# Quantised graph-convolution layer with layer norms and a conditional attention branch

A Trainium2 kernel in raw Bass, and a series of changes to it. Each change is traced through the code, then its result is given.

The kernel works on 16 row tiles held in `x_sb`, since `x_loads` has the six entries that `load_x(0)` to `load_x(5)` issue. In the first loop the scalar engine runs `relu1`, the vector engine quantises each tile into `h_i`, the tensor engine transposes it through `psT`, and `support` multiplies the copy in `h_qT` by the quantised weight. The adjacency matrix arrives in chunks in `raw`, is split into `hi` and `lo`, and is multiplied by `sup` in `aggregate_first` and `aggregate`, after which a second normalisation leads to the stores. Each engine has its own instruction stream, and counting semaphores order every handover and every reuse of a slot. A flag computed from the adjacency values selects a further attention branch.

## The inputs

The reference program's inputs, by name, type and shape:

~~~text
x: float32 [2048, 512]
adj: float32 [2048, 2048]
L0_gnn_adj_scaling_factor: float32 []
L0_gnn_weight: float32 [512, 512]
L0_gnn_wgt_alpha: float32 []
L0_gnn_act_alpha: float32 []
L0_gnn_act_alpha2: float32 []
L1_gnn_rel_pair_index: int32 [10000, 2]
L1_gnn_Wq: float32 [512, 512]
L1_gnn_bq: float32 [512]
L1_gnn_Wk: float32 [512, 512]
L1_gnn_bk: float32 [512]
~~~

## The kernel

This version passes the check below. Parts that the changes do not touch are left out, as marked.

~~~python
from contextlib import ExitStack
import concourse.bass as bass
from concourse import mybir
ALU = mybir.AluOpType
ACT = mybir.ActivationFunctionType
AX_X = mybir.AxisListType.X
F32 = mybir.dt.float32
F32R = mybir.dt.float32r
BF16 = mybir.dt.bfloat16
U8 = mybir.dt.uint8
I16 = mybir.dt.int16
I32 = mybir.dt.int32
P = 128
EPS = 1e-5
ACT_LEVELS = 15.0
WGT_LEVELS = 7.0
BELOW_ONE = 1.0 - 2.0**-24
S_SCALE, S_WA, S_AA, S_AA2 = range(4)
C_RSC, C_RWA, C_RAA, C_RAA2, C_QIN, C_SUP0, C_SUP, C_OUT0, C_OUT, C_W = range(10)
W_MEAN, W_D, W_SQ, W_VAR, W_INV, W_ROOT, W_SCALE, W_BIAS = range(8)
def gnn_kernel(nc, x, adj, adj_t, weight, scalars, pairs, wq_t, bq, wk_t, bk, is_pair, out):
    N, D = x.shape
    T = N // P
    KD = D // P
    GT = 4
    G = T // GT
    CHUNK = T * P
    PIECE = CHUNK // 4
    NE = pairs.shape[0]
    EP = next(p for p in range(P, 0, -1) if NE % p == 0)
    EC = NE // EP
    HEADS = 8
    DK = D // HEADS
    LAG = 2
    WARM_SUMS, WARM_FIRST, WARM_T, WARM_S = 14, 14, (12, 4), (0, 12)
    RAW = 7
    PARTS = 3
    RING = 4
    ctx = ExitStack()
    with ctx:
        def sb(name, shape, dt):
            return ctx.enter_context(nc.sbuf_tensor(name, shape, dt))
        def ps(name, shape, dt):
            return ctx.enter_context(nc.psum_tensor(name, shape, dt))
        def align(at):
            return (at + 31) // 32 * 32
        def over(name, shape, dt, at):
            return nc.alloc_sbuf_tensor_at(name, shape, dt, offset=at)
        def sem(name):
            return ctx.enter_context(nc.semaphore(name))
        x_sb = sb("x_sb", [P, T, D], F32)
        sup_at = align(nc.sbuf_base)
        sup = sb("sup", [P, T, D], F32R)
        raw_at = align(nc.sbuf_base)
        raw = sb("raw", [P, RAW, CHUNK], F32)
        parts_at = align(nc.sbuf_base)
        hi = sb("hi", [P, PARTS, CHUNK], F32R)
        lo = sb("lo", [P, PARTS, CHUNK], F32R)
        w_sb = sb("w_sb", [P, KD, D], F32)
        w_i_at = align(nc.sbuf_base)
        w_i = sb("w_i", [P, KD, D], I16)
        w_q = sb("w_q", [P, KD, D], BF16)
        ring = sb("ring", [P, RING, D], F32)
        h_i = sb("h_i", [P, 2, D], I16)
        h_qT = sb("h_qT", [P, 2, D], BF16)
        z_sup = sb("z_sup", [P, 2, D], I16)
        junk = sb("junk", [P, CHUNK], U8)
        ident = sb("ident", [P, P], BF16)
        ones = sb("ones", [P, P], F32)
        sc = sb("sc", [P, 4], F32)
        cn = sb("cn", [P, 10], F32)
        below = sb("below", [P, 1], F32)
        screen = sb("screen", [P, T], F32)
        ones_row = sb("ones_row", [P, 2], F32)
        flag = sb("flag", [P, 1], I32)
        w_st = sb("w_st", [P, KD, 6], F32)
        w_half = sb("w_half", [P, 2], F32)
        w_mv = sb("w_mv", [P, 2], F32)
        w_sm = sb("w_sm", [P, 8], F32)
# ... lines 80 to 83 left out
        rv = sb("rv", [P, T], F32)
        rs = sb("rs", [P, T], F32)
        nt = sb("nt", [P, T], F32)
        nm = sb("nm", [P, T], F32)
        row = 4 * N
        kT = over("kT", [P, KD, N], F32, sup_at)
        qT = over("qT", [P, KD, N], F32, parts_at)
        wqT_sb = over("wqT_sb", [P, KD, D], F32, parts_at + 4 * row)
        wkT_sb = over("wkT_sb", [P, KD, D], F32, parts_at + 5 * row)
        on_diag = over("on_diag", [P, N], F32, parts_at + 4 * row)
        attn_T = over("attn_T", [P, N], F32, parts_at + 5 * row)
# ... lines 95 to 97 left out
        ident32 = sb("ident32", [P, P], F32)
        bias_q = sb("bias_q", [P, KD], F32)
        bias_k = sb("bias_k", [P, KD], F32)
        pair_sb = over("pair_sb", [P, EC, 2], I32, parts_at)
        pair_at = over("pair_at", [P, EC], I32, parts_at + row)
        row_id = sb("row_id", [P, 1], F32)
        soft = sb("soft", [P, 4], F32)
        h_stage, q_stage, hT_stage, out_stage = (ring[:, b, :] for b in range(RING))
        acc = [ps(f"acc{b}", [P, D], F32) for b in range(8)]
        ps_S = [acc[6], acc[7]]
        psT = [acc[4][:, :].bitcast(BF16)[:, 0:D], acc[5][:, :].bitcast(BF16)[:, 0:D]]
        psT_i = [acc[4][:, :].bitcast(I16)[:, 0:D], acc[5][:, :].bitcast(I16)[:, 0:D]]
        first_ln = [(0, 1), (1, 1)] + [(t, 2) for t in range(2, T, 2)]
        second_ln = [(0, GT)] + [(t, 1) for t in range(GT, T)]
        FIRST = len(first_ln)
        x_loads = [(0, 1), (1, 1), (2, 2)] + [(g * GT, GT) for g in range(1, G)]
        x_in = [sem(f"x_in{n}") for n in range(len(x_loads))]
        w_in = [sem(f"w_in{k}") for k in range(KD)]
        sc_in = sem("sc_in")
        adj_in = [sem(f"adj_in{b}") for b in range(RAW)]
# ... lines 118 to 126 left out
        w_bias = sem("w_bias")
        w_rounded = sem("w_rounded")
        wq_ready = sem("wq_ready")
        consts_ready = sem("consts_ready")
        x0_summed = sem("x0_summed")
        x0_squared = sem("x0_squared")
        x0_var = sem("x0_var")
        var_ready = sem("var_ready")
        nm_ready = sem("nm_ready")
        inverse_ready = sem("inverse_ready")
        root_ready = sem("root_ready")
        r_ready = sem("r_ready")
        relu_ready = sem("relu_ready")
        hq_ready = sem("hq_ready")
        hqT_in_psum = sem("hqT_in_psum")
        hqT_ready = sem("hqT_ready")
        sup_in_psum = sem("sup_in_psum")
        z_ready = sem("z_ready")
        sup_ready = sem("sup_ready")
        hi_piece = sem("hi_piece")
        lo_piece = sem("lo_piece")
        hi_ready = sem("hi_ready")
        lo_ready = sem("lo_ready")
        screened = sem("screened")
        chunk_used = sem("chunk_used")
        acc_done = sem("acc_done")
        x1_ready = sem("x1_ready")
        yp_ready = sem("yp_ready")
        out_ready = sem("out_ready")
        last_out_ready = sem("last_out_ready")
        out_stored = [sem(f"out_stored{b}") for b in range(RING)]
        row_counted = sem("row_counted")
        flag_sum = sem("flag_sum")
# ... lines 160 to 188 left out
        def ws(i):
            return w_sm[:, i:i + 1]
        def wait_hi(eng, k):
            if k <= GT:
                eng.wait_ge(hi_piece, 4 * (k + 1))
            else:
                eng.wait_ge(hi_ready, k - GT)
        def wait_lo(eng, k):
            if k <= GT:
                eng.wait_ge(lo_piece, 4 * (k + 1))
            else:
                eng.wait_ge(lo_ready, k - GT)
        def wait_part_free(eng, k):
            if PARTS <= k < PARTS + GT - 1:
                eng.wait_ge(chunk_used, k - PARTS + 1)
            elif k >= PARTS:
                eng.wait_ge(acc_done, k - PARTS + 1)
        halves = [slice(0, D // 2), slice(D // 2, D)]
        last_halves = [(acc[(T - 1) % 8], halves[0]), (acc[(T - 3) % 8], halves[1])]
        def first_no(t):
            return next(n + 1 for n, (a, m) in enumerate(first_ln) if a <= t < a + m)
        def second_no(t):
            return FIRST + next(n + 1 for n, (a, m) in enumerate(second_ln) if a <= t < a + m)
        block = ctx.enter_context(nc.Block())
        def general(eng):
            eng.wait_ge(flag_ready, 1)
            return eng.If(eng.value_load(flag[0:1, 0:1]) > 0)
        def one_ahead(eng, *sems):
            for s, step in sems:
                eng.sem_inc(s, step)
        @block.sync
        def _(sp):
            def load_x(n):
                a, m = x_loads[n]
                sp.dma_start(x_sb[:, a:a + m, :],
                             x[a * P:(a + m) * P, :].rearrange("(t p) d -> p t d", p=P)).then_inc(x_in[n], 16)
            def load_w(k):
                sp.dma_start(w_sb[:, k, :], weight[k * P:(k + 1) * P, :]).then_inc(w_in[k], 16)
            def load_adj(k):
                if k >= RAW:
                    wait_lo(sp, k - RAW)
                    sp.wait_ge(screened, k - RAW + 1)
                sp.dma_start(raw[:, k % RAW, :], adj_t[k]).then_inc(adj_in[k % RAW], 16)
            def store(t):
                for n, cols in enumerate([slice(0, D)] if t < T - 1 else halves):
                    if t < T - 1:
                        sp.wait_ge(out_ready, t + 1)
                    else:
                        sp.wait_ge(last_out_ready, n + 1)
                    sp.dma_start(out[t * P:(t + 1) * P, cols], ring[:, t % RING, cols]).then_inc(out_stored[t % RING], 16)
            load_x(0)
            for k in range(KD):
                load_w(k)
            load_x(1)
            load_x(2)
            load_adj(0)
            load_x(3)
            load_adj(1)
            load_x(4)
            load_adj(2)
            load_x(5)
            for k in range(3, RAW):
                load_adj(k)
            nxt = RAW
            for s in range(GT, T):
                upto = min(T, RAW + 2 * (s - GT + 1))
                while nxt < upto:
                    load_adj(nxt)
                    nxt += 1
                for t in (range(GT) if s == GT else [s - 1]):
                    store(t)
            sp.wait_ge(flag_ready, 1)
            found = sp.value_load(flag[0:1, 0:1])
            store(T - 1)
            for b in range(RING):
                sp.wait_ge(out_stored[b], 16 * (T // RING + (b == (T - 1) % RING)))
            with sp.If(found > 0):
                one_ahead(sp, (g_out_stored, 16))
                sp.sem_inc(first_stored, 1)
# ... lines 268 to 284 left out
        def _(act):
            def split_piece(p):
                k, q = p // 4, p % 4
                if q == 0:
                    act.wait_ge(adj_in[k % RAW], 16 * (k // RAW + 1))
                    wait_part_free(act, k)
                cols = slice(q * PIECE, (q + 1) * PIECE)
                nc.scalar.activation(hi[:, k % PARTS, cols], raw[:, k % RAW, cols], ACT.Copy).then_inc(hi_piece, 1)
            def split_hi(k):
                act.wait_ge(adj_in[k % RAW], 16 * (k // RAW + 1))
                wait_part_free(act, k)
                nc.scalar.activation(hi[:, k % PARTS, :], raw[:, k % RAW, :], ACT.Copy).then_inc(hi_ready, 1)
            def root(n, a, m):
                act.wait_ge(inverse_ready, n)
                nc.scalar.activation(rs[:, a:a + m], rv[:, a:a + m], ACT.Sqrt).then_inc(root_ready, 1)
            def screen_ones(k):
                act.wait_ge(adj_in[k % RAW], 16 * (k // RAW + 1))
                if k:
                    act.wait_ge(screened, k)
                nc.scalar.activation(junk[:, :], raw[:, k % RAW, :], ACT.Relu, bias=below[:, :],
                                     accum_out=screen[:, k:k + 1]).then_inc(screened, 1)
            def relu1(j):
                act.wait_ge(nm_ready, first_no(j))
                if j >= RING:
                    act.wait_ge(hq_ready, j - RING + 1)
                nc.scalar.activation(ring[:, j % RING, :], x_sb[:, j, :], ACT.Relu,
                                     bias=nm[:, j:j + 1]).then_inc(relu_ready, 1)
            def copy_T(j):
                act.wait_ge(hqT_in_psum, j + 1)
                if j >= 2:
                    act.wait_ge(sup_in_psum, j - 1)
                nc.scalar.activation(h_qT[:, j % 2, :], psT_i[j % 2], ACT.Copy).then_inc(hqT_ready, 1)
            def relu_sup(j):
                act.wait_ge(sup_in_psum, j + 1)
                if j >= 2:
                    act.wait_ge(sup_ready, j - 1)
                nc.scalar.activation(z_sup[:, j % 2, :], ps_S[j % 2][:, :], ACT.Relu,
                                     scale=cn[:, C_SUP:C_SUP + 1]).then_inc(z_ready, 1)
            def relu2(t):
                act.wait_ge(nm_ready, second_no(t))
                if t >= RING:
                    act.wait_ge(out_stored[t % RING], 16 * (t // RING))
                nc.scalar.activation(ring[:, t % RING, :], x_sb[:, t, :], ACT.Relu,
                                     bias=nm[:, t:t + 1]).then_inc(yp_ready, 1)
            def round_w(k):
                nc.scalar.activation(w_i[:, k, :], w_sb[:, k, :], ACT.Identity, bias=ws(W_BIAS),
                                     scale=ws(W_SCALE)).then_inc(w_rounded, 1)
            act.dma_start(sc[:, :], scalars.partition_broadcast(P)).then_inc(sc_in, 16)
            act.wait_ge(x_in[0], 16)
            nc.scalar.activation(junk[:, 0:D], x_sb[:, 0, :], ACT.Copy, accum_out=x0s[:, 0:1]).then_inc(x0_summed, 1)
            act.wait_ge(nm_ready, 1)
            nc.scalar.activation(junk[:, 0:D], x_sb[:, 0, :], ACT.Square, bias=nm[:, 0:1],
                                 accum_out=x0s[:, 1:2]).then_inc(x0_squared, 1)
            relu1(0)
            root(1, *first_ln[0])
            act.wait_ge(w_var, 1)
            W = D * D
            nc.scalar.activation(ws(W_ROOT), ws(W_INV), ACT.Sqrt, scale=-(W - 1.0) / W).then_inc(w_sd, 1)
            root(2, *first_ln[1])
            relu1(1)
            act.wait_ge(w_bias, 1)
            round_w(2)
            for j in range(T + LAG):
                if j < T:
                    copy_T(j)
                if j == 0:
                    round_w(3)
                if j % 2 == 0 and j + 2 < T:
                    n = first_no(j + 2)
                    root(n, *first_ln[n - 1])
                if j + 2 < T:
                    relu1(j + 2)
                if 1 <= j <= T:
                    relu_sup(j - 1)
                if j < T - 2:
                    split_piece(j)
                elif j <= T:
                    split_piece(2 * j - T + 2)
                    split_piece(2 * j - T + 3)
                if j == T + 1:
                    split_hi(GT + 1)
            act.wait_ge(const_ready, 3)
            seen = 0
            for s in range(GT, T):
                a, m = second_ln[s - GT]
                if s + 2 < T:
                    split_hi(s + 2)
                upto = min(s + 3, T, 2 * (s - GT + 1))
                if seen < upto:
                    screen_ones(seen)
                    seen += 1
                root(FIRST + 1 + s - GT, a, m)
                for t in range(a, a + m):
                    relu2(t)
# ... lines 379 to 381 left out
            assert seen == T
            root(FIRST + len(second_ln), T - 1, 1)
            with general(act):
                one_ahead(act, (g_qk_ready, 1))
                act.wait_ge(first_stored, 1)
                act.wait_ge(g_weights_in, 64)
                with act.Fori(0, T) as t:
                    act.wait_ge(g_projected, t + 2)
                    for o in range(KD):
                        nc.scalar.activation(qT[:, o, bass.ds(t * P, P)], acc[1][:, o * P:(o + 1) * P], ACT.Identity,
                                             bias=bias_q[:, o:o + 1])
# ... lines 393 to 395 left out
                with act.Fori(0, T) as t:
# ... lines 397 to 401 left out
                    act.wait_ge(g_out_in_psum, t + 1)
                    for b in range(KD):
                        ins = nc.scalar.activation(attn_T[:, b * D:(b + 1) * D], acc[b][:, :], ACT.Copy)
                    ins.then_inc(g_attnT_ready, 1)
        @block.gpsimd
        def _(pool):
            nc.gpsimd.memset(ident[:, :], 0.0).then_inc(ident_zero, 1)
            nc.gpsimd.memset(ones[:, :], 1.0).then_inc(const_ready, 1)
            pool.wait_ge(ident_zero, 1)
# ... lines 411 to 414 left out
            def chain(ins):
                done[0] += 1
                ins.then_inc(pool_chain, 1)
                pool.wait_ge(pool_chain, done[0])
            def negated_mean(n, a, m):
                pool.wait_ge(var_ready, n - 1)
                nc.gpsimd.tensor_scalar(nm[:, a:a + m], mv[:, a:a + m, 0], -1.0, None, ALU.mult).then_inc(nm_ready, 1)
            def refine(n, a, m, layer):
                r, v, q = rs[:, a:a + m], ve[:, a:a + m], nt[:, a:a + m]
                pool.wait_ge(root_ready, n)
                chain(nc.gpsimd.tensor_tensor(q, r, r, ALU.mult))
                chain(nc.gpsimd.tensor_tensor(q, q, v, ALU.mult))
                chain(nc.gpsimd.tensor_scalar(q, q, -0.5, 1.5, ALU.mult, ALU.add))
                ins = nc.gpsimd.tensor_tensor(r, r, q, ALU.mult)
                if layer == 0:
                    chain(ins)
                    pool.wait_ge(consts_ready, 1)
                    ins = nc.gpsimd.tensor_scalar(r, r, cn[:, C_QIN:C_QIN + 1], None, ALU.mult)
                ins.then_inc(r_ready, 1)
# ... lines 434 to 465 left out
        STEPS = 8 + 4 * HEADS - 1
        MASKED = 3e38
        DIAGONAL = 1e-7
        def general_vector(dve):
# ... lines 470 to 489 left out
            with dve.Fori(0, T) as t:
                done = [0]
                def chain(ins):
                    done[0] += 1
                    ins.then_inc(g_chain, 1)
                    dve.wait_ge(g_chain, t * STEPS + done[0])
# ... lines 496 to 508 left out
                for h in range(HEADS):
# ... lines 510 to 520 left out
                    if h == 0:
                        ins = nc.vector.tensor_scalar(attn, raw[:, 2, :], soft[:, 3:4], None, ALU.mult)
                    else:
                        ins = nc.vector.scalar_tensor_tensor(attn, raw[:, 2, :], soft[:, 3:4], attn, ALU.mult, ALU.add)
                    if h < HEADS - 1:
# ... lines 526 to 533 left out
        def _(dve):
            done = [0]
            def step(ins):
                done[0] += 1
                ins.then_inc(dve_chain, 1)
                return done[0]
            def chain(ins):
                dve.wait_ge(dve_chain, step(ins))
            def cc(i):
                return cn[:, i:i + 1]
            def scs(i):
                return sc[:, i:i + 1]
            def constants():
                dve.wait_ge(sc_in, 16)
                chain(nc.vector.reciprocal(cn[:, C_RSC:C_RAA2 + 1], sc[:, :]))
                nc.vector.tensor_scalar(cc(C_QIN), cc(C_RAA), ACT_LEVELS, None, ALU.mult)
                nc.vector.tensor_scalar(cc(C_W), cc(C_RWA), WGT_LEVELS, None, ALU.mult)
                nc.vector.scalar_tensor_tensor(cc(C_SUP0), scs(S_AA), 1.0 / WGT_LEVELS, scs(S_WA), ALU.mult, ALU.mult)
                chain(nc.vector.tensor_tensor(cc(C_OUT0), cc(C_RSC), scs(S_SCALE), ALU.mult))
                nc.vector.tensor_tensor(cc(C_SUP), cc(C_SUP0), cc(C_RAA2), ALU.mult)
                nc.vector.scalar_tensor_tensor(cc(C_OUT), cc(C_OUT0), 1.0 / ACT_LEVELS, scs(S_AA2), ALU.mult,
                                               ALU.mult).then_inc(consts_ready, 1)
            def wait_x(t):
                for n, (a, m) in enumerate(x_loads):
                    if a == t:
                        dve.wait_ge(x_in[n], 16)
            def stats(t):
                return nc.vector.bn_stats(st[:, t, :], x_sb[:, t, :])
            def mean_var(after, a, m):
                dve.wait_ge(dve_chain, after)
                for t in range(a, a + m):
                    ins = nc.vector.bn_aggr(mv[:, t, :], st[:, t, :])
                return step(ins)
            def variance(after, a, m):
                dve.wait_ge(dve_chain, after)
                nc.vector.tensor_scalar(ve[:, a:a + m], mv[:, a:a + m, 1], EPS, None, ALU.add).then_inc(var_ready, 1)
            def inverse(n, a, m):
                dve.wait_ge(var_ready, n - 1)
                nc.vector.reciprocal(rv[:, a:a + m], ve[:, a:a + m]).then_inc(inverse_ready, 1)
            def quantise_h(j):
                dve.wait_ge(relu_ready, j + 1)
                dve.wait_ge(r_ready, first_no(j))
                if j >= 2:
                    dve.wait_ge(hqT_in_psum, j - 1)
                nc.vector.tensor_scalar(h_i[:, j % 2, :], ring[:, j % RING, :], rs[:, j:j + 1], ACT_LEVELS, ALU.mult,
                                        ALU.min).then_inc(hq_ready, 1)
            def quantise_sup(i):
                dve.wait_ge(z_ready, i + 1)
                nc.vector.tensor_scalar(sup[:, i, :], z_sup[:, i % 2, :], ACT_LEVELS, None, ALU.min).then_inc(sup_ready, 1)
            def lo_of_piece(p):
                k, q = p // 4, p % 4
                dve.wait_ge(hi_piece, p + 1)
                cols = slice(q * PIECE, (q + 1) * PIECE)
                nc.vector.tensor_tensor(lo[:, k % PARTS, cols], raw[:, k % RAW, cols],
                                        hi[:, k % PARTS, cols].bitcast(F32), ALU.subtract).then_inc(lo_piece, 1)
            def split_lo(k):
                wait_hi(dve, k)
                nc.vector.tensor_tensor(lo[:, k % PARTS, :], raw[:, k % RAW, :], hi[:, k % PARTS, :].bitcast(F32),
                                        ALU.subtract).then_inc(lo_ready, 1)
            def result(t):
                dve.wait_ge(yp_ready, t + 1)
                dve.wait_ge(r_ready, second_no(t))
                nc.vector.scalar_tensor_tensor(ring[:, t % RING, :], ring[:, t % RING, :], rs[:, t:t + 1], x_sb[:, t, :],
                                               ALU.mult, ALU.add).then_inc(out_ready, 1)
            def last_result(t):
                n = FIRST + len(second_ln)
                r, v, q = (z[:, t:t + 1] for z in (rs, ve, nt))
                dve.wait_ge(out_stored[t % RING], 16 * (t // RING))
                relu_at = step(nc.vector.tensor_scalar(ring[:, t % RING, :], x_sb[:, t, :], mv[:, t, 0:1], 0.0,
                                                       ALU.subtract, ALU.max))
                dve.wait_ge(root_ready, n)
# ... lines 605 to 608 left out
                for cols in halves:
                    nc.vector.scalar_tensor_tensor(ring[:, t % RING, cols], ring[:, t % RING, cols], r, x_sb[:, t, cols],
                                                   ALU.mult, ALU.add).then_inc(last_out_ready, 1)
            def w_stats(k):
                dve.wait_ge(w_in[k], 16)
                return nc.vector.bn_stats(w_st[:, k, :], w_sb[:, k, :])
            def round_w(k):
                nc.vector.tensor_scalar(w_i[:, k, :], w_sb[:, k, :], ws(W_MEAN), ws(W_SCALE), ALU.subtract,
                                        ALU.mult).then_inc(dve_chain, 1)
                done[0] += 1
                return done[0]
            def clip_w(k):
                nc.vector.tensor_scalar(w_q[:, k, :], w_i[:, k, :], WGT_LEVELS, -WGT_LEVELS, ALU.min,
                                        ALU.max).then_inc(wq_ready, 1)
            constants()
            w_stats(0)
            chain(w_stats(1))
            nc.vector.bn_aggr(w_half[:, :], w_st[:, 0:KD // 2, :].rearrange("p k s -> p (k s)")).then_inc(w_sum, 1)
            w_stats(2)
            dve.wait_ge(x0_var, 1)
            nc.vector.reciprocal(rv[:, 0:1], ve[:, 0:1]).then_inc(inverse_ready, 1)
            after = step(w_stats(3))
            dve.wait_ge(w_tot, 1)
            nc.vector.tensor_scalar(ws(W_MEAN), ps_S[0][:, 0:1], 1.0 / P, None, ALU.mult)
# ... lines 633 to 637 left out
            wait_x(1)
            stats_at = step(stats(1))
            dve.wait_ge(w_tot, 2)
            chain(nc.vector.tensor_scalar(w_sm[:, W_D:W_SQ + 1], ps_S[1][:, 0:2], 1.0 / P, None, ALU.mult))
            chain(nc.vector.scalar_tensor_tensor(ws(W_VAR), ws(W_D), ws(W_D), ws(W_SQ), ALU.mult, ALU.subtract))
            nc.vector.reciprocal(ws(W_INV), ws(W_VAR)).then_inc(w_var, 1)
            W = D * D
            nc.vector.tensor_tensor(ws(W_MEAN), ws(W_MEAN), ws(W_D), ALU.add)
            nc.vector.tensor_scalar(ws(W_VAR), ws(W_VAR), -W / (W - 1.0), None, ALU.mult)
            variance(mean_var(stats_at, *first_ln[1]), *first_ln[1])
            quantise_h(0)
            dve.wait_ge(w_sd, 1)
            chain(nc.vector.tensor_tensor(ws(W_D), ws(W_ROOT), ws(W_ROOT), ALU.mult))
            nc.vector.tensor_tensor(ws(W_SQ), ws(W_ROOT), cc(C_W), ALU.mult)
            chain(nc.vector.scalar_tensor_tensor(ws(W_D), ws(W_D), -0.5, ws(W_VAR), ALU.mult, ALU.mult))
            nc.vector.scalar_tensor_tensor(ws(W_SCALE), ws(W_D), 1.5, ws(W_SQ), ALU.add, ALU.mult).then_inc(w_scale, 1)
            inverse(2, *first_ln[1])
            dve.wait_ge(w_scale, 1)
            nc.vector.scalar_tensor_tensor(ws(W_BIAS), ws(W_SCALE), -1.0, ws(W_MEAN), ALU.mult, ALU.mult).then_inc(w_bias, 1)
            rounded = [round_w(k) for k in range(KD // 2)]
            for k in range(KD // 2):
                dve.wait_ge(dve_chain, rounded[k])
                clip_w(k)
            wait_x(2)
            stats(2)
            after = step(stats(3))
            for k in range(KD // 2, KD):
                dve.wait_ge(w_rounded, k - KD // 2 + 1)
                clip_w(k)
            variance(mean_var(after, *first_ln[2]), *first_ln[2])
            inverse(3, *first_ln[2])
            nxt = 4
            for j in range(T + 2):
                if j + 1 < T:
                    quantise_h(j + 1)
                if 1 <= j <= T:
                    lo_of_piece(j - 1)
                if nxt < T:
                    wait_x(nxt)
                    ins = stats(nxt)
                    if nxt % 2:
                        n = first_no(nxt)
                        variance(mean_var(step(ins), *first_ln[n - 1]), *first_ln[n - 1])
                        inverse(n, *first_ln[n - 1])
                    nxt += 1
                if 1 <= j <= T:
                    quantise_sup(j - 1)
                if j == T:
                    lo_of_piece(T)
                    lo_of_piece(T + 1)
                if j == T + 1:
                    lo_of_piece(T + 2)
                    lo_of_piece(T + 3)
                    split_lo(GT + 1)
            for s in range(GT, T + 1):
                a, m = second_ln[s - GT]
                sources = ([(t, acc[t % 8], slice(0, D)) for t in range(a, a + m)] if s < T else
                           [(a, bank, cols) for bank, cols in last_halves])
                for n, (t, bank, cols) in enumerate(sources):
                    dve.wait_ge(acc_done, a + n + 1)
# ... lines 698 to 702 left out
                if s < T:
                    for t in range(a, a + m):
                        dve.wait_ge(x1_ready, t + 1)
                        ins = stats(t)
                    after = mean_var(step(ins), a, m)
                else:
                    dve.wait_ge(dve_chain, step(ins))
                    after = step(nc.vector.bn_aggr(mv[:, a, :], st[:, a:a + 2, :].rearrange("p h s -> p (h s)")))
                variance(after, a, m)
                inverse(FIRST + 1 + s - GT, a, m)
                if s == T:
                    last_result(a)
# ... lines 715 to 721 left out
                    chain(nc.vector.reduce_sum(ones_row[:, 0:1], screen[:, 0:T], AX_X))
                    nc.vector.tensor_scalar(ones_row[:, 1:2], ones_row[:, 0:1], 0.0, None, ALU.is_gt).then_inc(row_counted, 1)
                if s + 1 == T:
                    dve.wait_ge(flag_sum, 1)
                    nc.vector.tensor_copy(flag[:, :], acc[0][:, 0:1]).then_inc(flag_ready, 1)
            with general(dve):
                general_vector(dve)
        @block.tensor
        def _(pe):
            def transposes(j):
                pe.wait_ge(hq_ready, j + 1)
                if j >= 2:
                    pe.wait_ge(hqT_ready, j - 1)
                for k in range(KD):
                    ins = nc.tensor.transpose(psT[j % 2][:, k * P:(k + 1) * P],
                                              h_i[:, j % 2, k * P:(k + 1) * P].bitcast(BF16), ident[:, :])
                ins.then_inc(hqT_in_psum, 1)
            def support(j):
                pe.wait_ge(hqT_ready, j + 1)
                if j == 0:
                    pe.wait_ge(w_var, 1)
                if j >= 2:
                    pe.wait_ge(z_ready, j - 1)
                for k in range(KD):
                    if j == 0:
                        pe.wait_ge(wq_ready, k + 1)
                    ins = nc.tensor.matmul(ps_S[j % 2][:, :], h_qT[:, j % 2, k * P:(k + 1) * P], w_q[:, k, :],
                                           start=(k == 0), stop=(k == KD - 1))
                ins.then_inc(sup_in_psum, 1)
            def part(ring_of, slot, at):
                return ring_of[:, slot, at * P:(at + 1) * P]
            def aggregate_first(j):
# ... lines 754 to 757 left out
                for t in range(GT):
# ... lines 759 to 761 left out
                    if j == T - 1:
                        ins.then_inc(acc_done, 1)
                if j % GT == GT - 1 and j < T - 1:
                    ins.then_inc(chunk_used, 1)
            def aggregate(t):
# ... lines 767 to 769 left out
                if t >= 8:
                    pe.wait_ge(x1_ready, t - 8 + 1)
                for bank, cols in [(acc[t % 8], slice(0, D))] if t < T - 1 else last_halves:
                    if t == T - 1 and cols is halves[1]:
                        pe.wait_ge(x1_ready, T - 2)
                    for j in range(T):
                        nc.tensor.matmul(bank[:, cols], part(hi, k % PARTS, j), sup[:, j, cols],
                                         start=(j == 0), stop=False)
                        ins = nc.tensor.matmul(bank[:, cols], part(lo, k % PARTS, j), sup[:, j, cols],
                                               start=False, stop=(j == T - 1))
                    ins.then_inc(acc_done, 1)
            pe.wait_ge(const_ready, 2)
            def warm_up(count):
                for _ in range(count):
                    nc.tensor.matmul(acc[0][:, 0:P], ident[:, :], ident[:, :], start=True, stop=True)
            pe.wait_ge(w_sum, 1)
            nc.tensor.matmul(ps_S[0][:, 0:1], ones[:, :], w_half[:, 0:1], start=True, stop=True).then_inc(w_tot, 1)
            warm_up(WARM_SUMS)
            pe.wait_ge(w_sum, 2)
            nc.tensor.matmul(ps_S[1][:, 0:2], ones[:, :], w_mv[:, :], start=True, stop=True).then_inc(w_tot, 1)
            warm_up(WARM_FIRST)
            for j in range(T + LAG):
                if j < T:
                    transposes(j)
                if j < LAG:
                    warm_up(WARM_T[j])
                if 1 <= j <= T:
                    support(j - 1)
                if j < LAG:
                    warm_up(WARM_S[j])
                if j >= LAG:
                    aggregate_first(j - LAG)
            for t in range(GT, T):
                if t == T - 1:
                    pe.wait_ge(row_counted, 1)
                    pe.wait_ge(x1_ready, 9)
                    nc.tensor.matmul(acc[0][:, 0:1], ones[:, :], ones_row[:, 1:2], start=True, stop=True).then_inc(flag_sum, 1)
                aggregate(t)
            with general(pe):
# ... lines 809 to 813 left out
                with pe.Fori(0, T) as t:
                    pe.wait_ge(g_h_staged, t + 1)
                    pe.wait_ge(g_hT_ready, t + 1)
                    for k in range(KD):
                        ins = nc.tensor.transpose(acc[0][:, k * P:(k + 1) * P], h_stage[:, k * P:(k + 1) * P], ident32[:, :])
                    ins.then_inc(g_hT_in_psum, 1)
                    pe.wait_ge(g_hT_ready, t + 2)
                    pe.wait_ge(g_qk_ready, t + 1)
                    for bank, w in ((acc[1], wqT_sb), (acc[2], wkT_sb)):
                        for o in range(KD):
                            for k in range(KD):
                                ins = nc.tensor.matmul(bank[:, o * P:(o + 1) * P], w[:, k, o * P:(o + 1) * P],
                                                       hT_stage[:, k * P:(k + 1) * P], start=(k == 0), stop=(k == KD - 1))
                    ins.then_inc(g_projected, 1)
                pe.wait_ge(g_qk_ready, T + 1)
                with pe.Fori(0, T) as t:
                    pe.wait_ge(g_q_staged, t + 1)
                    pe.wait_ge(g_out_ready, t + 1)
                    for h in range(HEADS):
                        if h >= 2:
                            pe.wait_ge(g_scores_read, t * HEADS + (h - 1))
                        lane = slice(DK * (h % 2), DK * (h % 2) + DK)
                        for b in range(KD):
                            ins = nc.tensor.matmul(acc[4 * (h % 2) + b][:, :], q_stage[lane, (h // 2) * P:(h // 2 + 1) * P],
                                                   kT[lane, h // 2, b * D:(b + 1) * D], start=True, stop=True)
# ... lines 839 to 849 left out
def kernel(x, adj, L0_gnn_adj_scaling_factor, L0_gnn_weight, L0_gnn_wgt_alpha, L0_gnn_act_alpha, L0_gnn_act_alpha2,
# ... lines 851 to 855 left out
    N, D = x.shape
    T, GT = N // P, 4
# ... lines 858 to 874 left out
    args = [nc.dram_tensor(n, a.shape, mybir.dt.from_np(a.dtype), kind="ExternalInput").ap() for n, a in arrays.items()]
    out = nc.dram_tensor("out", x.shape, F32, kind="ExternalOutput").ap()
    is_pair = nc.dram_tensor("is_pair", (N, N), F32, kind="Internal").ap()
# ... lines 878 to 881 left out
~~~

## The check

Each version is built for the chip and then run in the instruction-level simulator with its race detector on. The run must end, and the outputs must be finite and agree with the reference within bounds. A version can fail by a data race (a PSUM bank conflict among them), a semaphore race, a deadlock, NaN or inf, wrong values, a read of memory that it has not written, or a refusal by the build. The simulator fills memory that was never written with NaN and refuses most reads of bytes that still belong to an earlier tile.

## Change 1, to the kernel above

~~~diff
--- before.py
+++ after.py
@@ -32,6 +32,8 @@
     HEADS = 8
     DK = D // HEADS
     LAG = 2
+    TURN = 8
+    SLOTS = 4
     WARM_SUMS, WARM_FIRST, WARM_T, WARM_S = 14, 14, (12, 4), (0, 12)
     RAW = 7
     PARTS = 3
@@ -61,7 +63,8 @@
         w_i = sb("w_i", [P, KD, D], I16)
         w_q = sb("w_q", [P, KD, D], BF16)
         ring = sb("ring", [P, RING, D], F32)
-        h_i = sb("h_i", [P, 2, D], I16)
+        h_i = sb("h_i", [P, SLOTS, D], I16)
+        h_iT = sb("h_iT", [P, 2, KD, P], I16)
         h_qT = sb("h_qT", [P, 2, D], BF16)
         z_sup = sb("z_sup", [P, 2, D], I16)
         junk = sb("junk", [P, CHUNK], U8)
@@ -139,6 +142,7 @@
         relu_ready = sem("relu_ready")
         hq_ready = sem("hq_ready")
         hqT_in_psum = sem("hqT_in_psum")
+        h_turned = [sem(f"h_turned{b}") for b in range(2)]
         hqT_ready = sem("hqT_ready")
         sup_in_psum = sem("sup_in_psum")
         z_ready = sem("z_ready")
@@ -249,6 +253,11 @@
             load_x(5)
             for k in range(3, RAW):
                 load_adj(k)
+            for j in range(TURN, T):
+                sp.wait_ge(hq_ready, j + 1)
+                if j >= TURN + 2:
+                    sp.wait_ge(hqT_ready, j - 1)
+                sp.dma_start_transpose(h_iT[:, j % 2, :, :], h_i[:, j % SLOTS, :]).then_inc(h_turned[j % 2], 16)
             nxt = RAW
             for s in range(GT, T):
                 upto = min(T, RAW + 2 * (s - GT + 1))
@@ -310,10 +319,15 @@
                 nc.scalar.activation(ring[:, j % RING, :], x_sb[:, j, :], ACT.Relu,
                                      bias=nm[:, j:j + 1]).then_inc(relu_ready, 1)
             def copy_T(j):
-                act.wait_ge(hqT_in_psum, j + 1)
+                if j < TURN:
+                    act.wait_ge(hqT_in_psum, j + 1)
+                    turned = psT_i[j % 2]
+                else:
+                    act.wait_ge(h_turned[j % 2], 16 * ((j - TURN) // 2 + 1))
+                    turned = h_iT[:, j % 2, :, :].rearrange("p k i -> p (k i)")
                 if j >= 2:
                     act.wait_ge(sup_in_psum, j - 1)
-                nc.scalar.activation(h_qT[:, j % 2, :], psT_i[j % 2], ACT.Copy).then_inc(hqT_ready, 1)
+                nc.scalar.activation(h_qT[:, j % 2, :], turned, ACT.Copy).then_inc(hqT_ready, 1)
             def relu_sup(j):
                 act.wait_ge(sup_in_psum, j + 1)
                 if j >= 2:
@@ -349,11 +363,12 @@
                     copy_T(j)
                 if j == 0:
                     round_w(3)
-                if j % 2 == 0 and j + 2 < T:
-                    n = first_no(j + 2)
-                    root(n, *first_ln[n - 1])
-                if j + 2 < T:
-                    relu1(j + 2)
+                for t in (j + 2, j + 3):
+                    if t < T and (t < TURN and t == j + 2 or t >= TURN and t == j + 3):
+                        if t % 2 == 0:
+                            n = first_no(t)
+                            root(n, *first_ln[n - 1])
+                        relu1(t)
                 if 1 <= j <= T:
                     relu_sup(j - 1)
                 if j < T - 2:
@@ -573,9 +588,11 @@
             def quantise_h(j):
                 dve.wait_ge(relu_ready, j + 1)
                 dve.wait_ge(r_ready, first_no(j))
-                if j >= 2:
-                    dve.wait_ge(hqT_in_psum, j - 1)
-                nc.vector.tensor_scalar(h_i[:, j % 2, :], ring[:, j % RING, :], rs[:, j:j + 1], ACT_LEVELS, ALU.mult,
+                if SLOTS <= j < SLOTS + TURN:
+                    dve.wait_ge(hqT_in_psum, j - SLOTS + 1)
+                elif j >= SLOTS + TURN:
+                    dve.wait_ge(h_turned[j % 2], 16 * ((j - SLOTS - TURN) // 2 + 1))
+                nc.vector.tensor_scalar(h_i[:, j % SLOTS, :], ring[:, j % RING, :], rs[:, j:j + 1], ACT_LEVELS, ALU.mult,
                                         ALU.min).then_inc(hq_ready, 1)
             def quantise_sup(i):
                 dve.wait_ge(z_ready, i + 1)
@@ -734,7 +751,7 @@
                     pe.wait_ge(hqT_ready, j - 1)
                 for k in range(KD):
                     ins = nc.tensor.transpose(psT[j % 2][:, k * P:(k + 1) * P],
-                                              h_i[:, j % 2, k * P:(k + 1) * P].bitcast(BF16), ident[:, :])
+                                              h_i[:, j % SLOTS, k * P:(k + 1) * P].bitcast(BF16), ident[:, :])
                 ins.then_inc(hqT_in_psum, 1)
             def support(j):
                 pe.wait_ge(hqT_ready, j + 1)
@@ -789,7 +806,7 @@
             nc.tensor.matmul(ps_S[1][:, 0:2], ones[:, :], w_mv[:, :], start=True, stop=True).then_inc(w_tot, 1)
             warm_up(WARM_FIRST)
             for j in range(T + LAG):
-                if j < T:
+                if j < TURN:
                     transposes(j)
                 if j < LAG:
                     warm_up(WARM_T[j])
~~~

The change turns tiles from `TURN` on with `dma_start_transpose` into `h_iT` instead of on the tensor engine, gives `h_i` four slots, and issues `relu1` for those tiles one iteration earlier. Two things are to be checked: whether the waits in `quantise_h` cover the last reader of each reused `h_i` slot, and whether `h_iT` is overwritten only after `copy_T` has read it.

`quantise_h(j)` writes slot `j % SLOTS`, last held by tile j-4. For j from 4 to 11 the tensor engine read that tile; `hqT_in_psum` rises once per tile and must reach j-3, which counts tiles 0 to j-4. For j from 12 to 15 the DMA read tiles 8 to 11; the waits on `h_turned[j % 2]` are 16, 16, 32, 32, the exact totals. DMA j+2 waits for `hqT_ready` at j+1, and `copy_T(j)` waited for the full count, so two DMAs never share a semaphore in flight. The Trainium skill's page "DMA: Bandwidth & Descriptors" makes the full 16 the sign of completion. Every reuse of `h_i` is covered.

`h_iT` has two slots. From tile 10 on, `sp.wait_ge(hqT_ready, j - 1)` counts `copy_T` of tiles 0 to j-2, the slot's last reader.

The early `root(6)` stands in scalar iteration 5. Its `inverse(6)` stands in vector iteration 5 behind `quantise_h(6)` and `lo_of_piece(4)`, which need `relu1(6)` and `split_piece(4)` from scalar iteration 4, so both streams advance.

Verdict: it passes the check.

Result: the version passed the check.

## Change 2, on top of change 1

~~~diff
--- before.py
+++ after.py
@@ -685,18 +685,20 @@
             inverse(3, *first_ln[2])
             nxt = 4
             for j in range(T + 2):
-                if j + 1 < T:
-                    quantise_h(j + 1)
+                for t in (j + 1, j + 2):
+                    if t < T and (t < TURN and t == j + 1 or t == TURN and t == j + 2 or t > TURN and t == j + 2):
+                        quantise_h(t)
                 if 1 <= j <= T:
                     lo_of_piece(j - 1)
-                if nxt < T:
-                    wait_x(nxt)
-                    ins = stats(nxt)
-                    if nxt % 2:
-                        n = first_no(nxt)
-                        variance(mean_var(step(ins), *first_ln[n - 1]), *first_ln[n - 1])
-                        inverse(n, *first_ln[n - 1])
-                    nxt += 1
+                for _ in range(2 if 2 <= j < 4 else 1):
+                    if nxt < T:
+                        wait_x(nxt)
+                        ins = stats(nxt)
+                        if nxt % 2:
+                            n = first_no(nxt)
+                            variance(mean_var(step(ins), *first_ln[n - 1]), *first_ln[n - 1])
+                            inverse(n, *first_ln[n - 1])
+                        nxt += 1
                 if 1 <= j <= T:
                     quantise_sup(j - 1)
                 if j == T:
~~~

The change makes the vector engine run `quantise_h` one iteration earlier for tiles from `TURN` on, and take two `stats` steps in iterations 2 and 3. Two things are to be checked: whether everything `quantise_h(j + 2)` waits for can complete without later work of the vector engine's own stream, and whether `var_ready` and `inverse_ready` still count the `first_ln` groups in order.

For tiles from 8, `quantise_h(j + 2)` stands at the head of vector iteration j, with j from 6 to 13; for j = 6 `quantise_h(7)` stands in front of it. Its `relu1(j + 2)` stands in scalar iteration j-1, behind `copy_T(j - 1)`, whose tile was quantised in vector iteration j-2 or j-3. That `relu1` also needs `hq_ready` at j-1, met by `quantise_h(j - 2)`. The slot wait is for the turn of tile j-2, which needs the same call. `root` 6, 7, 8 and 9 stand in scalar iterations 5, 7, 9 and 11; the matching `inverse` calls stand in vector iterations 3, 5, 7 and 9. Everything waited for comes from earlier vector iterations.

`nxt` takes 4, 5, then 6 and 7 in iteration 2, 8 and 9 in iteration 3, then one each up to 15. Odd values 5 to 15 close groups 4 to 9 in order. Before the loop `var_ready` stands at 2 and `inverse_ready` at 3, so group n brings them to n-1 and n. `wait_x(8)` needs `load_x(4)`, which the sync engine issues before any wait. The counts keep their meaning.

Verdict: it passes the check.

Result: the version passed the check.

## Change 3, on top of change 2

~~~diff
--- before.py
+++ after.py
@@ -753,7 +753,7 @@
                     pe.wait_ge(hqT_ready, j - 1)
                 for k in range(KD):
                     ins = nc.tensor.transpose(psT[j % 2][:, k * P:(k + 1) * P],
-                                              h_i[:, j % SLOTS, k * P:(k + 1) * P].bitcast(BF16), ident[:, :])
+                                              h_i[:, j % 2, k * P:(k + 1) * P].bitcast(BF16), ident[:, :])
                 ins.then_inc(hqT_in_psum, 1)
             def support(j):
                 pe.wait_ge(hqT_ready, j + 1)
@@ -808,7 +808,7 @@
             nc.tensor.matmul(ps_S[1][:, 0:2], ones[:, :], w_mv[:, :], start=True, stop=True).then_inc(w_tot, 1)
             warm_up(WARM_FIRST)
             for j in range(T + LAG):
-                if j < TURN:
+                if j < T:
                     transposes(j)
                 if j < LAG:
                     warm_up(WARM_T[j])
~~~

The change makes the tensor engine run `transposes` for all `T` tiles and read `h_i` at slot `j % 2`, leaving the other engines' code as it was. Two things are to be checked: whether `transposes(j)` reads the `h_i` slot that `quantise_h(j)` wrote, and whether the wait before `quantise_h` rewrites a slot covers every read of that slot.

`quantise_h(j)` writes `h_i[:, j % SLOTS, :]` with `SLOTS` equal to 4, while `transposes(j)` now reads slot `j % 2`. Of tiles 0 to 7, tiles 0, 1, 4 and 5 agree. Tile 2 is written to slot 2 and read from slot 0, which holds tile 0; tiles 3, 6 and 7 miss in the same way. These values are wrong, but they are compared only when the run has ended, so the next fault is met first.

Slot 0 is read by `transposes` of every even tile, 0, 2, 4 and 6 among them, while the writer's wait on `hqT_in_psum` covers only the readers up to four tiles back. `quantise_h(4)` escapes: it needs `relu1(4)`, which stands on the scalar engine behind `copy_T(2)` and its wait for the third transpose. `quantise_h(8)`, in vector iteration 6, waits for `hqT_in_psum` at 5, which covers tiles 0 to 4. Its `relu1(8)` stands behind `copy_T(5)`, and the preceding `quantise_sup(4)` brings `support(4)` of tensor iteration 5. `transposes(6)` stands in tensor iteration 6, and nothing that `quantise_h(8)` waits for, directly or through another engine, waits for it. The write of `h_i` slot 0 is unordered against its read.

Verdict: it fails with a data race.

Result: the version failed with a data race.

~~~text
RaceCondition: Single-core race (core 0)
WRITE(h_i) without proper synchronization with prior op READ(h_i) which is PE instruction #135, but this WRITE is only synchronized with PE instructions through #126.
Prior Instruction I-2297 :  PE Matmult wait:S[hqT_ready]>=5 out=[dt.bfloat16@acc4_set:[[1024, 128], [1, 128]]] in=[dt.bfloat16@ident_set:[[128, 128], [1, 128]], dt.bfloat16@h_i_set:[[2048, 128], [1, 128]]] start_tensor_calc=True stop_tensor_calc=True is_transpose=True tile_size=(128, 128) tile_position=(0, 0) 
[cut]
~~~
